# A change to a kernel

A Trainium2 kernel in Tile for eight cores. Each change is traced through the code before it is run; then its result is given, and at the end why.

## The inputs

From the reference program:

~~~python
kernel_name = 'mk_perceiver_d1_seqx_r4_ec94cd'
~~~

The reference program's inputs, by name, type and shape, before any split over the cores:

~~~text
x: bfloat16 [4, 64, 256]
ctx_1024: bfloat16 [4, 1024, 256]
L0_xattn_Wq: bfloat16 [256, 1024]
L0_xattn_Wk: bfloat16 [256, 1024]
L0_xattn_Wv: bfloat16 [256, 1024]
L0_xattn_Wo: bfloat16 [1024, 256]
L0_xattn_bo: bfloat16 [256]
L0_attn_Wq: bfloat16 [256, 256]
L0_attn_Wk: bfloat16 [256, 256]
L0_attn_Wv: bfloat16 [256, 256]
L0_attn_rel_bias_table: bfloat16 [1023, 16]
L0_attn_ln_gamma: bfloat16 [256]
L0_attn_ln_beta: bfloat16 [256]
L0_ffn_Wq: bfloat16 [16, 256, 16]
L0_ffn_Wk: bfloat16 [16, 256, 16]
L0_ffn_Wv: bfloat16 [16, 256, 16]
L0_ffn_gate_W: bfloat16 [256, 8]
L0_ffn_W1: bfloat16 [8, 256, 1024]
L0_ffn_b1: bfloat16 [8, 1024]
L0_ffn_W2: bfloat16 [8, 1024, 256]
L0_ffn_b2: bfloat16 [8, 256]
L0_ffn_ln1_g: bfloat16 [256]
L0_ffn_ln1_b: bfloat16 [256]
L0_ffn_ln2_g: bfloat16 [256]
L0_ffn_ln2_b: bfloat16 [256]
~~~

## The kernel

This version passes the check below.

~~~python
from concourse import mybir
import concourse.bass as bass
BF = mybir.dt.bfloat16
F = mybir.dt.float32
FR = mybir.dt.float32r
ACT = mybir.ActivationFunctionType
OP = mybir.AluOpType
AX = mybir.AxisListType
ET = mybir.EngineType
GROUPS = [list(range(8))]
def input_shard_spec():
    ab = ("core_a", "core_b")
    return {
        "x": (ab, None, None),
        "ctx_1024": (ab, None, None),
        "L0_xattn_Wq": (None, "hbm"),
        "L0_xattn_Wk": (None, "hbm"),
        "L0_xattn_Wv": (None, "hbm"),
        "L0_xattn_Wo": ("hbm", None),
    }
def kernel(tc, ins, outs):
    nc = tc.nc
    V, S, G, T = nc.vector, nc.scalar, nc.gpsimd, nc.tensor
    S.preload_act_table_set("natural_log_exp_and_others")
    with tc.sbuf_pool(name="w", bufs=1) as wp, tc.sbuf_pool(name="a", bufs=1) as ap_, tc.sbuf_pool(name="r", bufs=2) as rp, \
            tc.manual_schedule(engines={ET.PE, ET.Activation, ET.DVE, ET.SP}):
        def wt(shape, dt, name):
            return wp.tile(shape, dt, name=name)
        def at(shape, dt, name):
            return ap_.tile(shape, dt, name=name)
        def rt(shape, dt, name):
            return rp.tile(shape, dt, name=name)
        ld = nc.sync.dma_start
        x_sb = wt([64, 256], BF, "x_sb")
        ld(x_sb[:], ins["x"][0])
        wk = wt([128, 2, 512], BF, "wk")
        ld(wk[:], ins["L0_xattn_Wk"].rearrange("(k p) f -> p k f", p=128))
        wq = wt([128, 2, 512], BF, "wq")
        ld(wq[:], ins["L0_xattn_Wq"].rearrange("(k p) f -> p k f", p=128))
        cv = ins["ctx_1024"][0].rearrange("(t p) d -> p t d", p=128)
        ctx = []
        for q in range(2):
            c_ = wt([128, 4, 256], BF, f"ctx{q}")
            ld(c_[:], cv[:, 4 * q:4 * q + 4])
            ctx.append(c_)
        wv = wt([128, 2, 512], BF, "wv")
        ld(wv[:], ins["L0_xattn_Wv"].rearrange("(k p) f -> p k f", p=128))
        wo = wt([128, 4, 256], BF, "wo")
        ld(wo[:], ins["L0_xattn_Wo"].rearrange("(k p) f -> p k f", p=128))
        def bcast_row(name, nm, n=64):
            t = wt([n, 256], BF, nm)
            ld(t[:], bass.AP(tensor=ins[name], offset=0, ap=[[0, n], [1, 256]]))
            return t
        bo = bcast_row("L0_xattn_bo", "bo")
        waT = []
        for nm in ("q", "k", "v"):
            t = wt([128, 2, 256], BF, "wa" + nm)
            ld(t[:], ins["L0_attn_W" + nm].rearrange("(k p) f -> p k f", p=128))
            waT.append(t)
        brow = wt([64, 64, 16], BF, "brow")
        ld(brow[:].rearrange("p i h -> p (i h)"), bass.AP(tensor=ins["L0_attn_rel_bias_table"], offset=0, ap=[[16, 64], [1, 1024]]))
        ag, ab = bcast_row("L0_attn_ln_gamma", "ag"), bcast_row("L0_attn_ln_beta", "ab")
        wf = []
        for nm in ("q", "k", "v"):
            t = wt([128, 2, 16, 16], BF, "wf" + nm)
            for k in range(2):
                ld(t[:, k], ins["L0_ffn_W" + nm][:, k * 128:(k + 1) * 128, :].rearrange("h p f -> p h f"))
            wf.append(t)
        onesb = wt([128, 512], BF, "onesb")
        V.memset(onesb[:], 1.0)
        ones = wt([128, 128], F, "ones")
        V.memset(ones[:], 1.0)
        eps = wt([128, 1], F, "eps")
        V.memset(eps[:], 1e-5)
        zf = wt([128, 288], F, "zf")
        V.memset(zf[:], 0.0)
        idb = wt([128, 128], BF, "idb")
        G.affine_select(out=idb[:], in_=onesb[:, 0:128], pattern=[[-1, 128]], compare_op=OP.is_equal, fill=0.0, base=0, channel_multiplier=1)
        pv = nc.vector.partition_id()
        par = pv % 2
        pb = (pv // 2) * 2
        ps_ = nc.scalar.partition_id()
        spar = ps_ % 2
        def stats(src):
            n = src.shape[0]
            bn = rt([64, 6], F, "bn")
            V.bn_stats(bn[0:n], src)
            mv = rt([64, 2], F, "mv")
            V.bn_aggr(mv[0:n], bn[0:n])
            lv = rt([64, 1], F, "lv")
            S.activation(lv[0:n], mv[0:n, 1:2], ACT.Ln, bias=eps[0:n], scale=1.0)
            rs = rt([64, 1], F, "rs")
            S.activation(rs[0:n], lv[0:n], ACT.Exp, scale=-0.5)
            return mv[0:n, 0:1], rs[0:n]
        part = at([64, 256], F, "part")
        xb = at([64, 256], F, "xb")
        with tc.psum_pool(name="psS", bufs=2) as pS, tc.psum_pool(name="psT", bufs=2) as pT, tc.psum_pool(name="psM", bufs=1) as pM:
            scr = pS.tile([128, 1024], F, name="s")
            def warm(n, w=512):
                for i in range(n):
                    T.matmul(scr[:, 0:w], onesb[:, 0:128], onesb[:, 0:w], start=True, stop=True)
            warm(6)
            wkp = pT.tile([128, 4, 256], BF, name="t")
            for c in range(4):
                for k in range(2):
                    T.transpose(wkp[:, c, k * 128:(k + 1) * 128], wk[:, k, c * 128:(c + 1) * 128], idb[:])
            mu, rs = stats(x_sb[:])
            xn = at([64, 256], BF, "xn")
            V.tensor_scalar(xn[:], x_sb[:], mu, rs, op0=OP.subtract, op1=OP.mult)
            xnp = pT.tile([128, 2, 64], BF, name="t")
            for k in range(2):
                T.transpose(xnp[:, k], xn[:, k * 128:(k + 1) * 128], idb[0:64, 0:64])
            wkT = [at([128, 2, 256], BF, f"wkT{h}") for h in range(2)]
            S.copy(wkT[0][:], wkp[:, 0:2])
            xnT = at([128, 2, 64], BF, "xnT")
            V.tensor_copy(xnT[:], xnp[:])
            V.tensor_copy(wkT[1][:], wkp[:, 2:4])
            qp = pM.tile([128, 4, 64], F, name="m0")
            for c in range(4):
                for k in range(2):
                    T.matmul(qp[:, c], wq[:, k, c * 128:(c + 1) * 128], xnT[:, k], start=(k == 0), stop=(k == 1))
            qT = at([128, 4, 64], BF, "qT")
            S.activation(qT[:], qp[:], ACT.Copy, scale=0.125)
            warm(2)
            QT = [at([128, 2, 128], BF, f"QT{t}") for t in range(4)]
            Qp = [pS.tile([128, 4, 2, 2, 64], F, name="s")]
            def qk(t):
                pr, h = t // 2, t % 2
                for c in range(2):
                    for k in range(2):
                        T.matmul(Qp[0][:, t, k, c], wkT[h][64 * pr:64 * pr + 64, c, k * 128:(k + 1) * 128], qT[64 * pr:64 * pr + 64, 2 * h + c], start=True, stop=True)
            def qev(t, eng):
                eng(QT[t][:], Qp[0][:, t].rearrange("p k c i -> p k (c i)"))
            ctxT = [[at([128, 512], BF, f"ctxT{q}{k}") for k in range(2)] for q in range(2)]
            ctp = {}
            def ctx_tr(q):
                ps = pT.tile([128, 2, 4, 128], BF, name="t")
                for k in range(2):
                    for t in range(4):
                        T.transpose(ps[:, k, t], ctx[q][:, t, k * 128:(k + 1) * 128], idb[:])
                ctp[q] = ps
            def ctx_ev(q, k, eng):
                eng(ctxT[q][k][:], ctp[q][:, k].rearrange("p a b -> p (a b)"))
            sps, P, sm, Pn, PTp, PT = {}, {}, {}, {}, {}, {}
            def sim(t, q):
                if q == 0:
                    sps[t] = pS.tile([128, 1024], F, name="s")
                for k in range(2):
                    T.matmul(sps[t][:, q * 512:(q + 1) * 512], QT[t][:, k], ctxT[q][k][:], start=(k == 0), stop=(k == 1))
            def mxe(t):
                nm = rt([128, 1], F, "nm")
                V.tensor_reduce(nm[:], sps[t][:], axis=AX.X, op=OP.max, negate=True)
                P[t] = rt([128, 1024], BF, "P")
                sm[t] = rt([128, 1], F, "sm")
                S.activation(P[t][:], sps[t][:], ACT.Exp, bias=nm[:], scale=1.0, accum_out=sm[t][:])
            def norm(t):
                ri = rt([128, 1], F, "ri")
                V.reciprocal(ri[:], sm[t][:])
                Pn[t] = rt([128, 1024], BF, "Pn")
                V.tensor_scalar(Pn[t][:], P[t][:], ri[:], None, op0=OP.mult)
            def tr(t):
                PTp[t] = pT.tile([128, 8, 128], BF, name="t")
                for j in range(8):
                    T.transpose(PTp[t][:, j], Pn[t][:, j * 128:(j + 1) * 128], idb[:])
                PT[t] = [rt([128, 4, 128], BF, f"PT{q}") for q in range(2)]
            def pev(t, q):
                (S.copy if q else V.tensor_copy)(PT[t][q][:], PTp[t][:, 4 * q:4 * q + 4])
            ZT = [at([128, 2, 128], BF, f"ZT{t}") for t in range(4)]
            zps = {}
            def zmm(t):
                zps[t] = pM.tile([128, 2, 128], F, name=f"m{t % 2}")
                for j in range(8):
                    for k in range(2):
                        T.matmul(zps[t][:, k], ctx[j // 4][:, j % 4, k * 128:(k + 1) * 128], PT[t][j // 4][:, j % 4], start=(j == 0 and k == 0), stop=(j == 7), skip_group_check=True)
            oT = [at([128, 2, 64], BF, f"oT{h}") for h in range(2)]
            ops = {}
            def out(pr, h):
                t = 2 * pr + h
                for c in range(2):
                    hd = 2 * (2 * h + c) + pr
                    for k in range(2):
                        T.matmul(ops[0][64 * pr:64 * pr + 64, h, c], wv[:, k, hd * 64:(hd + 1) * 64], ZT[t][:, k, c * 64:c * 64 + 64], start=(k == 0), stop=(k == 1))
            qk(0)
            qk(1)
            ctx_tr(0)
            qk(2)
            qk(3)
            qev(0, V.tensor_copy)
            qev(1, S.copy)
            ctx_ev(0, 0, V.tensor_copy)
            ctx_ev(0, 1, S.copy)
            ctx_tr(1)
            warm(2)
            sim(0, 0)
            qev(2, V.tensor_copy)
            ctx_ev(1, 0, V.tensor_copy)
            ctx_ev(1, 1, S.copy)
            qev(3, S.copy)
            sim(0, 1)
            sim(1, 0)
            sim(1, 1)
            mxe(0)
            mxe(1)
            norm(0)
            tr(0)
            pev(0, 0)
            pev(0, 1)
            sim(2, 0)
            sim(2, 1)
            norm(1)
            tr(1)
            zmm(0)
            mxe(2)
            pev(1, 0)
            pev(1, 1)
            S.copy(ZT[0][:], zps[0][:])
            sim(3, 0)
            sim(3, 1)
            zmm(1)
            mxe(3)
            norm(2)
            tr(2)
            pev(2, 0)
            pev(2, 1)
            S.copy(ZT[1][:], zps[1][:])
            zmm(2)
            norm(3)
            tr(3)
            pev(3, 0)
            pev(3, 1)
            S.copy(ZT[2][:], zps[2][:])
            ops[0] = pS.tile([128, 2, 2, 64], F, name="s")
            out(0, 0)
            out(0, 1)
            out(1, 0)
            V.tensor_copy(oT[0][:], ops[0][:, 0])
            S.copy(oT[1][0:64], ops[0][0:64, 1])
            zmm(3)
            V.tensor_copy(ZT[3][:, 0], zps[3][:, 0])
            S.copy(ZT[3][:, 1], zps[3][:, 1])
            yp = pM.tile([64, 256], F, name="m0")
            for c in range(2):
                T.matmul(yp[:], oT[0][:, c], wo[:, c], start=(c == 0), stop=False)
            out(1, 1)
            V.tensor_copy(oT[1][64:128], ops[0][64:128, 1])
            for c in range(2):
                T.matmul(yp[:], oT[1][:, c], wo[:, 2 + c], start=False, stop=(c == 1))
            G.tensor_tensor(xb[:], x_sb[:], bo[:], op=OP.add)
            G.tensor_scalar(xb[:], xb[:], 0.5, None, op0=OP.mult)
            V.tensor_tensor(part[:], yp[:], xb[:], op=OP.add)
        every = at([64, 8, 256], F, "every")
        with tc.collective(replica_groups=GROUPS, shared_outs=[every[:]], sems=1) as cc:
            (recv,) = cc.sems
            inc = cc.remote_dma_broadcast_einops(every[:], part[:], remote_sem=recv, repeat="R p f -> S p R f")
            cc.wait_inc(recv, inc, acquire=[every[:]])
        W1 = [wt([128, 2, 1024], BF, f"W1_{e}") for e in range(8)]
        W2 = [wt([128, 8, 256], BF, f"W2_{e}") for e in range(8)]
        def ldW1(e):
            ld(W1[e][:], ins["L0_ffn_W1"][e].rearrange("(k p) f -> p k f", p=128))
        def ldW2(e):
            ld(W2[e][:], ins["L0_ffn_W2"][e].rearrange("(k p) f -> p k f", p=128))
        gate = wt([128, 2, 8], BF, "gate")
        ld(gate[:], ins["L0_ffn_gate_W"].rearrange("(k p) e -> p k e", p=128))
        g1, b1r = bcast_row("L0_ffn_ln1_g", "g1", 32), bcast_row("L0_ffn_ln1_b", "b1r", 32)
        g2, b2r = bcast_row("L0_ffn_ln2_g", "g2", 32), bcast_row("L0_ffn_ln2_b", "b2r", 32)
        eb1 = wt([16, 4, 128], BF, "eb1")
        ld(eb1[:], ins["L0_ffn_b1"].rearrange("(a b) (t p) -> (b t) a p", b=2, p=128))
        eb2 = wt([8, 256], BF, "eb2")
        ld(eb2[:], ins["L0_ffn_b2"][:, :])
        for e in range(2):
            ldW1(e)
        gdum = wt([1, 4], F, "gdum")
        ld(gdum[:], part[0:1, 0:4])
        for e in range(2, 8):
            ldW1(e)
        for e in range(8):
            ldW2(e)
        def asel(out, in_, pattern, base, cm, op=OP.is_equal, fill=0.0):
            G.affine_select(out=out, in_=in_, pattern=pattern, compare_op=op, fill=fill, base=base, channel_multiplier=cm)
        idf = wt([128, 128], F, "idf")
        asel(idf[:], ones[:], [[-1, 128]], 0, 1)
        idr = wt([128, 128], FR, "idr")
        G.tensor_copy(idr[:], idf[:])
        m4 = wt([128, 4], F, "m4")
        G.memset(m4[:], 0.0)
        for b in range(2):
            asel(m4[64 * b:64 * b + 64], ones[64 * b:64 * b + 64, 0:4], [[-16, 4]], 0, 1, op=OP.is_ge)
            asel(m4[64 * b:64 * b + 64], m4[64 * b:64 * b + 64], [[16, 4]], 15, -1, op=OP.is_ge)
        qzB, qzC, vblks = [], [], []
        for e in range(2):
            t = wt([128, 2, 64], FR, f"qzB{e}")
            G.tensor_copy(t[:].rearrange("p a b -> p (a b)"), zf[:, 0:128])
            qzB.append(t)
            t = wt([128, 4, 32], FR, f"qzC{e}")
            G.tensor_copy(t[:].rearrange("p a b -> p (a b)"), zf[:, 0:128])
            qzC.append(t)
        for st_ in range(2):
            vb = wt([128, 8, 2, 18], FR, f"vblk{st_}")
            G.tensor_copy(vb[:].rearrange("p a b c -> p (a b c)"), zf[:])
            for b in range(2):
                G.tensor_copy(vb[64 * b:64 * b + 64, :, b, 16:18], ones[64 * b:64 * b + 64, 0:16].rearrange("p (a b) -> p a b", a=8))
            vblks.append(vb)
        Bfr = wt([128, 8, 64], FR, "Bfr")
        arev = wt([64, 2, 64], BF, "arev")
        asel(arev[:], onesb[0:64, 0:128].rearrange("p (a b) -> p a b", a=2), [[0, 2], [1, 64]], -63, 1)
        WF = [t[:].rearrange("p k h f -> p k (h f)") for t in wf]
        negm2 = wt([128, 96], BF, "negm2")
        G.memset(negm2[:], 0.0)
        for b in range(4):
            asel(negm2[32 * b:32 * b + 32], negm2[32 * b:32 * b + 32], [[-1, 96]], 32, 1, op=OP.is_ge, fill=-1e30)
        sel16 = wt([16, 16, 32], BF, "sel16")
        asel(sel16[:], onesb[0:16].rearrange("p (a b) -> p a b", a=16), [[-1, 16], [0, 32]], 0, 1)
        sel2 = wt([8, 8, 32], BF, "sel2")
        asel(sel2[:], onesb[0:8, 0:256].rearrange("p (a b) -> p a b", a=8), [[-1, 8], [0, 32]], 0, 1)
        istk = wt([128, 32], FR, "istk")
        bm = wt([128, 4], F, "bm")
        for b in range(4):
            asel(istk[32 * b:32 * b + 32], ones[32 * b:32 * b + 32, 0:32], [[-1, 32]], 0, 1)
        asel(bm[:], ones[:, 0:4], [[-32, 4]], 0, 1, op=OP.is_ge)
        asel(bm[:], bm[:], [[32, 4]], 31, -1, op=OP.is_ge)
        with tc.psum_pool(name="psB", bufs=7) as pB, tc.psum_pool(name="psW", bufs=1) as pW:
            def pt(shape, dt=F):
                return pB.tile(shape, dt, name="b")
            scr = pW.tile([128, 512], F, name="scr")
            def warm(n, w=512):
                for i in range(n):
                    T.matmul(scr[:, 0:w], onesb[:, 0:128], onesb[:, 0:w], start=True, stop=True)
            WA = []
            for i, t in enumerate(waT):
                ps = pt([128, 2, 256], BF)
                for k in range(2):
                    for e in range(2):
                        T.transpose(ps[:, k, e * 128:(e + 1) * 128], t[:, e, k * 128:(k + 1) * 128], idb[:])
                w = wt([128, 2, 256], BF, f"WA{i}")
                S.copy(w[:], ps[:])
                WA.append(w[:])
            for q in range(2):
                ps = pt([128, 32, 16])
                T.matmul(ps[:].rearrange("p i h -> p (i h)"), arev[:].rearrange("p a b -> p (a b)"), brow[:, 32 * q:32 * q + 32].rearrange("p i h -> p (i h)"), start=True, stop=True)
                for b in range(2):
                    (S.copy if q else V.tensor_copy)(Bfr[64 * b:64 * b + 64, :, 32 * q:32 * q + 32], ps[64 * b:64 * b + 64].rearrange("p i (a b) -> p a b i", b=2)[:, :, b])
            warm(6)
            negm = wt([128, 64], BF, "negm")
            selp = wt([64, 32], FR, "selp")
            V.tensor_copy(negm[:], negm2[:, bass.ds(32 - 32 * par, 64)])
            V.tensor_copy(selp[:], idf[0:64, bass.ds(32 * par, 32)])
            x1 = at([64, 256], F, "x1")
            V.tensor_tensor(x1[:], every[:, bass.ds(pb, 1)].rearrange("p a f -> p (a f)"), every[:, bass.ds(pb + 1, 1)].rearrange("p a f -> p (a f)"), op=OP.add)
            def project(src, W, qz, own):
                ps = pt([128, 2, 64], FR)
                for k in range(2):
                    T.transpose(ps[:, k], src[:, k * 128:(k + 1) * 128], idr[0:64, 0:64])
                xh = rt([128, 2, 64], BF, "xh")
                V.tensor_copy(xh[:], ps[:])
                xl = rt([128, 2, 64], BF, "xl")
                V.tensor_tensor(xl[:], ps[:], xh[:], op=OP.subtract)
                kxs, kq = [], []
                for e in range(2):
                    kq.append(pt([128, 2, 64]))
                for w in (1, 0):
                    for e in range(2):
                        for x_ in (xh, xl):
                            for k in range(2):
                                T.matmul(kq[e][:, w], W[w][:, k, e * 128:(e + 1) * 128], x_[:, k], start=(k == 0 and x_ is xh), stop=(k == 1 and x_ is xl))
                for e in range(2):
                    kx = rt([128, 4, 64], FR, f"kx{e}")
                    V.tensor_tensor(kx[:], kq[e][:, 1].unsqueeze(1).broadcast_to([128, 4, 64]), m4[:].unsqueeze(2).broadcast_to([128, 4, 64]), op=OP.mult)
                    kxs.append(kx)
                    for s in range(2):
                        if own:
                            S.copy(qz[e][64 * s:64 * s + 64, 2 * e + s], kq[e][64 * s:64 * s + 64, 0, bass.ds(32 * spar, 32)])
                        else:
                            S.copy(qz[e][64 * s:64 * s + 64, s], kq[e][64 * s:64 * s + 64, 0])
                return kxs, (xh, xl)
            def values(xT, W, vblk):
                vp = pt([128, 256])
                for x_ in xT:
                    for k in range(2):
                        for b in range(2):
                            T.matmul(vp[64 * b:64 * b + 64], x_[:, k], W[2][:, k], start=(k == 0 and x_ is xT[0]), stop=(k == 1 and x_ is xT[1]))
                vv = vp[:].rearrange("p (a b f) -> p a b f", a=8, b=2)
                for b in range(2):
                    S.copy(vblk[64 * b:64 * b + 64, :, b, 0:16], vv[64 * b:64 * b + 64, :, b, :])
            def softmax_un(sp, n):
                m = rt([128, n], F, "mx")
                V.tensor_reduce(m[:], sp[:], axis=AX.X, op=OP.max)
                sc = rt([128, n, 64], F, "sc")
                V.tensor_tensor(sc[:], sp[:], m[:].unsqueeze(2).broadcast_to([128, n, 64]), op=OP.subtract)
                pe = rt([128, n * 64], FR, "pe")
                S.activation(pe[:], sc[:].rearrange("p a b -> p (a b)"), ACT.Exp, scale=0.0625)
                return pe
            def ln_apply(os_, n, gam, res, out):
                mu, rs = stats(os_)
                tmp = rt([64, 256], F, "lt")
                V.scalar_tensor_tensor(tmp[0:n], os_, mu, gam, op0=OP.subtract, op1=OP.mult)
                V.scalar_tensor_tensor(out, tmp[0:n], rs, res, op0=OP.mult, op1=OP.add)
            mu, rs = stats(x1[:])
            xn1 = at([64, 256], FR, "xn1")
            V.tensor_scalar(xn1[:], x1[:], mu, rs, op0=OP.subtract, op1=OP.mult)
            x1b = at([64, 256], F, "x1b")
            G.tensor_tensor(x1b[:], x1[:], ab[:], op=OP.add)
            kxs, xT = project(xn1, WA, qzB, False)
            sp = []
            for e in range(2):
                p = pt([128, 4, 64])
                T.matmul(p[:].rearrange("p a b -> p (a b)"), qzB[e][:].rearrange("p a b -> p (a b)"), kxs[e][:].rearrange("p a b -> p (a b)"), start=True, stop=True)
                sp.append(p)
            values(xT, WA, vblks[0])
            vblk = vblks[0]
            ob = pt([64, 8, 2, 18])
            for a in range(8):
                T.matmul(ob[:, a].rearrange("p b f -> p (b f)"), Bfr[:, a], vblk[:, a].rearrange("p b f -> p (b f)"), start=True, stop=True)
            pes = [softmax_un(sp[e], 4) for e in range(2)]
            obs = at([64, 16, 16], F, "obs")
            o = pt([64, 8, 2, 18])
            for e in range(2):
                tp = pt([128, 2, 128], FR)
                for c in range(2):
                    T.transpose(tp[:, c], pes[e][:, c * 128:(c + 1) * 128], idr[:])
                pT_ = rt([128, 2, 128], FR, "pT")
                (S.copy if e == 0 else V.tensor_copy)(pT_[:], tp[:])
                if e == 0:
                    S.copy(obs[:], ob[:].rearrange("p a b f -> p (a b) f")[:, :, 0:16])
                for s in range(2):
                    for c in range(2):
                        a = 4 * e + 2 * s + c
                        T.matmul(o[:, a].rearrange("p b f -> p (b f)"), pT_[:, c, s * 64:(s + 1) * 64], vblk[:, a].rearrange("p b f -> p (b f)"), start=True, stop=True)
            o16 = o[:].rearrange("p a b f -> p (a b) f")
            ri = at([64, 16], F, "riB")
            V.reciprocal(ri[:], o16[:, :, 16])
            os_ = at([64, 256], F, "osB")
            os3 = os_[:].rearrange("p (a b) -> p a b", a=16)
            V.tensor_tensor(os3, o16[:, :, 0:16], ri[:].unsqueeze(2).broadcast_to([64, 16, 16]), op=OP.mult)
            V.tensor_tensor(os3, os3, obs[:], op=OP.add)
            x2 = at([64, 256], F, "x2")
            ln_apply(os_[:], 64, ag[:], x1b[:], x2[:])
            mu, rs = stats(x2[:])
            xr = [at([64, 256], FR, f"xr{i}") for i in range(2)]
            n2 = xr[1]
            V.tensor_scalar(n2[:], x2[:], mu, rs, op0=OP.subtract, op1=OP.mult)
            G.tensor_copy(xr[0][:], x2[:])
        with tc.psum_pool(name="psC", bufs=4) as pB, tc.psum_pool(name="psH", bufs=1) as pH:
            def pt(shape, dt=F):
                return pB.tile(shape, dt, name="b")
            hps = [pH.tile([128, 2, 8, 32], F, name=f"h{i}") for i in range(4)]
            for i in range(4):
                T.matmul(hps[i][:].rearrange("p a b c -> p (a b c)"), eb1[:, i], sel16[:].rearrange("p a b -> p (a b)"), start=True, stop=False, skip_group_check=True)
            kxs, xT = project(n2, WF, qzC, True)
            sp = pt([128, 4, 64])
            spf = sp[:].rearrange("p a b -> p (a b)")
            T.matmul(sp[:], idb[:], negm[:].unsqueeze(1).broadcast_to([128, 4, 64]), start=True, stop=False)
            for e in range(2):
                T.matmul(spf, qzC[e][:].rearrange("p a b -> p (a b)"), kxs[e][:].rearrange("p a b -> p (a b)"), start=False, stop=(e == 1))
            vblk = vblks[1]
            values(xT, WF, vblk)
            pe = softmax_un(sp, 4)
            own = pt([32, 2, 256])
            for i in range(2):
                T.matmul(own[:, i], selp[:], xr[i][:], start=True, stop=True)
            owns = at([32, 2, 256], F, "owns")
            S.copy(owns[:], own[:])
            n2b = at([32, 256], F, "n2b")
            G.tensor_tensor(n2b[:], owns[:, 1], b1r[:], op=OP.add)
            xb2 = at([32, 256], F, "xb2")
            G.tensor_tensor(xb2[:], owns[:, 0], b2r[:], op=OP.add)
            o = pt([32, 8, 2, 18])
            tp = pt([128, 2, 128], FR)
            for c in range(2):
                T.transpose(tp[:, c], pe[:, c * 128:(c + 1) * 128], idr[:])
            pTs = [rt([128, 128], FR, f"pTc{c}") for c in range(2)]
            V.tensor_copy(pTs[0][:], tp[:, 0])
            S.copy(pTs[1][:], tp[:, 1])
            for c in range(2):
                for es in range(4):
                    a = 2 * es + c
                    T.matmul(o[:, a].rearrange("p b f -> p (b f)"), pTs[c][:, es * 32:(es + 1) * 32], vblk[:, a].rearrange("p b f -> p (b f)"), start=True, stop=True)
            o16 = o[:].rearrange("p a b f -> p (a b) f")
            ri = at([32, 16], F, "riC")
            V.reciprocal(ri[:], o16[:, :, 16])
            os_ = at([32, 256], F, "osC")
            V.tensor_tensor(os_[:].rearrange("p (a b) -> p a b", a=16), o16[:, :, 0:16], ri[:].unsqueeze(2).broadcast_to([32, 16, 16]), op=OP.mult)
            y = at([32, 256], F, "y")
            ln_apply(os_[:], 32, g1[:], n2b[:], y[:])
            xy = at([32, 256], F, "xy")
            G.tensor_tensor(xy[:], xb2[:], y[:], op=OP.add)
            yps = pt([128, 2, 32])
            for k in range(2):
                T.transpose(yps[:, k], y[:, k * 128:(k + 1) * 128], idf[0:32, 0:32])
            yT = at([128, 2, 4, 32], BF, "yT")
            V.tensor_copy(yT[:], yps[:].unsqueeze(2).broadcast_to([128, 2, 4, 32]))
            yTl = at([128, 2, 4, 32], BF, "yTl")
            V.tensor_tensor(yTl[:], yps[:].unsqueeze(2).broadcast_to([128, 2, 4, 32]), yT[:], op=OP.subtract)
            o2 = [pt([128, 256]) for g in range(2)]
            def gemm1(e):
                for t in range(8):
                    for k in range(2):
                        T.matmul(hps[e // 2][:, e % 2, t], W1[e][:, k, t * 128:(t + 1) * 128], yT[:, k, 0], start=False, stop=(k == 1 and t == 7 and e % 2 == 1), skip_group_check=True)
            hs = [at([128, 2, 8, 32], BF, f"hs{i}") for i in range(4)]
            def relu(i):
                if i % 2 == 0:
                    S.activation(hs[i][:], hps[i][:], ACT.Relu)
                else:
                    V.tensor_scalar(hs[i][:], hps[i][:], 0.0, None, op0=OP.max)
            def gemm2(g):
                for t in range(8):
                    for c in range(4):
                        e = 4 * g + c
                        T.matmul(o2[g][32 * c:32 * c + 32], hs[e // 2][:, e % 2, t], W2[e][:, t], start=False, stop=(t == 7), skip_group_check=True)
            for g in range(2):
                T.matmul(o2[g][:], sel2[:, 4 * g:4 * g + 4].rearrange("p a b -> p (a b)"), eb2[:], start=True, stop=False, skip_group_check=True)
            gemm1(0)
            lg = pt([128, 8])
            for y_ in (yT, yTl):
                for k in range(2):
                    T.matmul(lg[:], y_[:, k].rearrange("p a b -> p (a b)"), gate[:, k], start=(k == 0 and y_ is yT), stop=(k == 1 and y_ is yTl))
            gemm1(1)
            gemm1(2)
            gemm1(3)
            m8 = at([128, 8], F, "m8")
            ls = at([128, 8], F, "ls")
            V.tensor_copy(ls[:], lg[:])
            V.max(m8[:], ls[:])
            nm1 = at([128, 1], F, "nm1")
            V.tensor_scalar(nm1[:], m8[:, 0:1], -1.0, None, op0=OP.mult)
            ex = at([128, 8], F, "ex")
            S.activation(ex[:], ls[:], ACT.Exp, bias=nm1[:], scale=1.0)
            relu(0)
            gemm1(4)
            gemm1(5)
            wx = at([128, 2, 4], F, "wx")
            den = at([128, 1], F, "den")
            V.scalar_tensor_tensor(wx[:].rearrange("p a b -> p (a b)"), ls[:], m8[:, 1:2], ex[:], op0=OP.is_ge, op1=OP.mult, accum_out=den[:])
            relu(1)
            gemm2(0)
            gemm1(6)
            gemm1(7)
            rd = at([128, 1], F, "rd")
            V.reciprocal(rd[:], den[:])
            wm = at([128, 2, 4], F, "wm")
            V.tensor_tensor(wm[:], wx[:], bm[:].unsqueeze(1).broadcast_to([128, 2, 4]), op=OP.mult)
            wr = at([128, 2], F, "wr")
            V.tensor_reduce(wr[:], wm[:], axis=AX.X, op=OP.add)
            w2 = at([128, 2], F, "w2")
            V.tensor_scalar(w2[:], wr[:], rd[:], None, op0=OP.mult)
            relu(2)
            S.activation(hs[3][:, 0], hps[3][:, 0], ACT.Relu)
            V.tensor_scalar(hs[3][:, 1], hps[3][:, 1], 0.0, None, op0=OP.max)
            os2 = [at([128, 256], FR, f"os2{g}") for g in range(2)]
            S.activation(os2[0][:], o2[0][:], ACT.Identity, scale=w2[:, 0:1])
            gemm2(1)
            V.tensor_scalar(os2[1][:], o2[1][:], w2[:, 1:2], None, op0=OP.mult)
            fp = pt([32, 256])
            for g in range(2):
                T.matmul(fp[:], istk[:], os2[g][:], start=(g == 0), stop=(g == 1))
            fo = at([32, 256], BF, "fo")
            ln_apply(fp[:], 32, g2[:], xy[:], fo[:])
            ev3 = at([32, 8, 256], BF, "ev3")
            with tc.collective(replica_groups=GROUPS, shared_outs=[ev3[:]], sems=1) as cc:
                (recv,) = cc.sems
                inc = cc.remote_dma_broadcast_einops(ev3[:], fo[:], remote_sem=recv, repeat="R p f -> S p R f")
                cc.wait_inc(recv, inc, acquire=[ev3[:]])
            ld(outs[0].rearrange("b (u t) d -> t b u d", u=2), ev3[:].rearrange("p (b u) f -> p b u f", u=2))
~~~

## The check

Each version is built for the chip and then run in the instruction-level simulator with its race detector on. The run must end, and the outputs must be finite and agree with the reference within bounds. A version can fail by a data race, a semaphore race, a deadlock, NaN or inf, wrong values, a read of memory that it has not written, or a refusal by the build. The simulator fills memory that was never written with NaN and refuses most reads of bytes that still belong to an earlier tile. Tile gives a tile its slot at its first write; tiles of one tag take their slots in the order in which the code first writes them, while other ready work may be reordered; a deadlock over slots is found when the kernel is built. The race detector takes semaphore waits and drains, with what follows from them, as order. Queue order serves between TensorE's matmuls and transposes, except in the row-tile case below; on another engine it does not order a compute instruction's write after an earlier compute instruction's read, whatever the distance. It also counts as data races, when nothing orders them, two engines on one PSUM bank and 32-partition quadrant, reads included; two matmuls from different row tiles of one tiling mode into one bank and quadrant; and two Pool instructions in which different Q7 cores both read or both write the same 16 partitions, the cores being counted from each operand's start partition. A wait on an engine's compute instruction covers its earlier compute instructions. Most reads of SBUF or PSUM bytes last written under another tensor's name are refused, padding included.

## Change 1, to the kernel above

~~~diff
--- before.py
+++ after.py
@@ -81,10 +81,11 @@
         pb = (pv // 2) * 2
         ps_ = nc.scalar.partition_id()
         spar = ps_ % 2
-        def stats(src):
+        def stats(src, bn=None):
             n = src.shape[0]
-            bn = rt([64, 6], F, "bn")
-            V.bn_stats(bn[0:n], src)
+            if bn is None:
+                bn = rt([64, 6], F, "bn")
+                V.bn_stats(bn[0:n], src)
             mv = rt([64, 2], F, "mv")
             V.bn_aggr(mv[0:n], bn[0:n])
             lv = rt([64, 1], F, "lv")
@@ -94,53 +95,73 @@
             return mv[0:n, 0:1], rs[0:n]
         part = at([64, 256], F, "part")
         xb = at([64, 256], F, "xb")
-        with tc.psum_pool(name="psS", bufs=2) as pS, tc.psum_pool(name="psT", bufs=2) as pT, tc.psum_pool(name="psM", bufs=1) as pM:
-            scr = pS.tile([128, 1024], F, name="s")
+        QT = [at([128, 2, 128], BF, f"QT{t}") for t in range(4)]
+        ctxT = [[at([128, 512], BF, f"ctxT{q}{k}") for k in range(2)] for q in range(2)]
+        with tc.psum_pool(name="psU", bufs=8) as pU:
+            def ut(shape, dt=F):
+                return pU.tile(shape, dt, name="u")
+            scr = ut([128, 512])
             def warm(n, w=512):
                 for i in range(n):
                     T.matmul(scr[:, 0:w], onesb[:, 0:128], onesb[:, 0:w], start=True, stop=True)
             warm(6)
-            wkp = pT.tile([128, 4, 256], BF, name="t")
-            for c in range(4):
-                for k in range(2):
-                    T.transpose(wkp[:, c, k * 128:(k + 1) * 128], wk[:, k, c * 128:(c + 1) * 128], idb[:])
+            wkp = [ut([128, 2, 256], BF) for h in range(2)]
+            def wk_tr(h):
+                for c in range(2):
+                    for k in range(2):
+                        T.transpose(wkp[h][:, c, k * 128:(k + 1) * 128], wk[:, k, (2 * h + c) * 128:(2 * h + c + 1) * 128], idb[:])
+            wk_tr(0)
             mu, rs = stats(x_sb[:])
             xn = at([64, 256], BF, "xn")
             V.tensor_scalar(xn[:], x_sb[:], mu, rs, op0=OP.subtract, op1=OP.mult)
-            xnp = pT.tile([128, 2, 64], BF, name="t")
+            xnp = ut([128, 2, 64], BF)
             for k in range(2):
                 T.transpose(xnp[:, k], xn[:, k * 128:(k + 1) * 128], idb[0:64, 0:64])
+            wk_tr(1)
             wkT = [at([128, 2, 256], BF, f"wkT{h}") for h in range(2)]
-            S.copy(wkT[0][:], wkp[:, 0:2])
+            S.copy(wkT[0][:], wkp[0][:])
             xnT = at([128, 2, 64], BF, "xnT")
             V.tensor_copy(xnT[:], xnp[:])
-            V.tensor_copy(wkT[1][:], wkp[:, 2:4])
-            qp = pM.tile([128, 4, 64], F, name="m0")
+            V.tensor_copy(wkT[1][:], wkp[1][:])
+            qp = ut([128, 4, 64])
             for c in range(4):
                 for k in range(2):
                     T.matmul(qp[:, c], wq[:, k, c * 128:(c + 1) * 128], xnT[:, k], start=(k == 0), stop=(k == 1))
             qT = at([128, 4, 64], BF, "qT")
             S.activation(qT[:], qp[:], ACT.Copy, scale=0.125)
-            warm(2)
-            QT = [at([128, 2, 128], BF, f"QT{t}") for t in range(4)]
-            Qp = [pS.tile([128, 4, 2, 2, 64], F, name="s")]
+            warm(1)
+            Qp = [ut([128, 2, 2, 2, 64]) for pr in range(2)]
+            ctp = {}
             def qk(t):
                 pr, h = t // 2, t % 2
                 for c in range(2):
                     for k in range(2):
-                        T.matmul(Qp[0][:, t, k, c], wkT[h][64 * pr:64 * pr + 64, c, k * 128:(k + 1) * 128], qT[64 * pr:64 * pr + 64, 2 * h + c], start=True, stop=True)
+                        T.matmul(Qp[pr][:, h, k, c], wkT[h][64 * pr:64 * pr + 64, c, k * 128:(k + 1) * 128], qT[64 * pr:64 * pr + 64, 2 * h + c], start=True, stop=True)
             def qev(t, eng):
-                eng(QT[t][:], Qp[0][:, t].rearrange("p k c i -> p k (c i)"))
-            ctxT = [[at([128, 512], BF, f"ctxT{q}{k}") for k in range(2)] for q in range(2)]
-            ctp = {}
-            def ctx_tr(q):
-                ps = pT.tile([128, 2, 4, 128], BF, name="t")
-                for k in range(2):
-                    for t in range(4):
-                        T.transpose(ps[:, k, t], ctx[q][:, t, k * 128:(k + 1) * 128], idb[:])
-                ctp[q] = ps
+                eng(QT[t][:], Qp[t // 2][:, t % 2].rearrange("p k c i -> p k (c i)"))
+            def ctx_tr(q, k):
+                ctp[q, k] = ut([128, 4, 128], BF)
+                for t in range(4):
+                    T.transpose(ctp[q, k][:, t], ctx[q][:, t, k * 128:(k + 1) * 128], idb[:])
             def ctx_ev(q, k, eng):
-                eng(ctxT[q][k][:], ctp[q][:, k].rearrange("p a b -> p (a b)"))
+                eng(ctxT[q][k][:], ctp[q, k][:].rearrange("p a b -> p (a b)"))
+            qk(0)
+            qk(1)
+            ctx_tr(0, 0)
+            ctx_tr(0, 1)
+            qk(2)
+            qk(3)
+            ctx_tr(1, 0)
+            ctx_tr(1, 1)
+            qev(0, V.tensor_copy)
+            ctx_ev(0, 0, V.tensor_copy)
+            ctx_ev(0, 1, S.copy)
+            ctx_ev(1, 0, V.tensor_copy)
+            qev(1, S.copy)
+            ctx_ev(1, 1, S.copy)
+            qev(2, V.tensor_copy)
+            qev(3, V.tensor_copy)
+        with tc.psum_pool(name="psT", bufs=2) as pT, tc.psum_pool(name="psM", bufs=1) as pM, tc.psum_pool(name="psS", bufs=2) as pS:
             sps, P, sm, Pn, PTp, PT = {}, {}, {}, {}, {}, {}
             def sim(t, q):
                 if q == 0:
@@ -159,13 +180,13 @@
                 Pn[t] = rt([128, 1024], BF, "Pn")
                 V.tensor_scalar(Pn[t][:], P[t][:], ri[:], None, op0=OP.mult)
             def tr(t):
-                PTp[t] = pT.tile([128, 8, 128], BF, name="t")
+                PTp[t] = [pT.tile([128, 4, 128], BF, name="t") for q in range(2)]
                 for j in range(8):
-                    T.transpose(PTp[t][:, j], Pn[t][:, j * 128:(j + 1) * 128], idb[:])
+                    T.transpose(PTp[t][j // 4][:, j % 4], Pn[t][:, j * 128:(j + 1) * 128], idb[:])
                 PT[t] = [rt([128, 4, 128], BF, f"PT{q}") for q in range(2)]
             def pev(t, q):
-                (S.copy if q else V.tensor_copy)(PT[t][q][:], PTp[t][:, 4 * q:4 * q + 4])
-            ZT = [at([128, 2, 128], BF, f"ZT{t}") for t in range(4)]
+                (S.copy if q else V.tensor_copy)(PT[t][q][:], PTp[t][q][:])
+            ZT = [at([128, 2, 128], BF, f"ZT{t}") for t in range(3)]
             zps = {}
             def zmm(t):
                 zps[t] = pM.tile([128, 2, 128], F, name=f"m{t % 2}")
@@ -174,28 +195,12 @@
                         T.matmul(zps[t][:, k], ctx[j // 4][:, j % 4, k * 128:(k + 1) * 128], PT[t][j // 4][:, j % 4], start=(j == 0 and k == 0), stop=(j == 7), skip_group_check=True)
             oT = [at([128, 2, 64], BF, f"oT{h}") for h in range(2)]
             ops = {}
-            def out(pr, h):
-                t = 2 * pr + h
+            def out(pr, h, z):
                 for c in range(2):
                     hd = 2 * (2 * h + c) + pr
                     for k in range(2):
-                        T.matmul(ops[0][64 * pr:64 * pr + 64, h, c], wv[:, k, hd * 64:(hd + 1) * 64], ZT[t][:, k, c * 64:c * 64 + 64], start=(k == 0), stop=(k == 1))
-            qk(0)
-            qk(1)
-            ctx_tr(0)
-            qk(2)
-            qk(3)
-            qev(0, V.tensor_copy)
-            qev(1, S.copy)
-            ctx_ev(0, 0, V.tensor_copy)
-            ctx_ev(0, 1, S.copy)
-            ctx_tr(1)
-            warm(2)
+                        T.matmul(ops[0][64 * pr:64 * pr + 64, h, c], wv[:, k, hd * 64:(hd + 1) * 64], z(k)[:, c * 64:c * 64 + 64], start=(k == 0), stop=(k == 1))
             sim(0, 0)
-            qev(2, V.tensor_copy)
-            ctx_ev(1, 0, V.tensor_copy)
-            ctx_ev(1, 1, S.copy)
-            qev(3, S.copy)
             sim(0, 1)
             sim(1, 0)
             sim(1, 1)
@@ -203,45 +208,50 @@
             mxe(1)
             norm(0)
             tr(0)
-            pev(0, 0)
-            pev(0, 1)
             sim(2, 0)
             sim(2, 1)
             norm(1)
+            pev(0, 0)
+            pev(0, 1)
             tr(1)
-            zmm(0)
+            sim(3, 0)
+            sim(3, 1)
             mxe(2)
             pev(1, 0)
             pev(1, 1)
+            zmm(0)
+            mxe(3)
             S.copy(ZT[0][:], zps[0][:])
-            sim(3, 0)
-            sim(3, 1)
+            norm(2)
             zmm(1)
-            mxe(3)
-            norm(2)
             tr(2)
+            norm(3)
             pev(2, 0)
             pev(2, 1)
+            tr(3)
             S.copy(ZT[1][:], zps[1][:])
             zmm(2)
-            norm(3)
-            tr(3)
             pev(3, 0)
             pev(3, 1)
-            S.copy(ZT[2][:], zps[2][:])
             ops[0] = pS.tile([128, 2, 2, 64], F, name="s")
-            out(0, 0)
-            out(0, 1)
-            out(1, 0)
-            V.tensor_copy(oT[0][:], ops[0][:, 0])
+            z3 = [pM.tile([128, 128], F, name="m1"), pS.tile([128, 128], F, name="s")]
+            ZT3 = [at([128, 128], BF, f"ZT3{k}") for k in range(2)]
+            for k in range(2):
+                for j in range(8):
+                    T.matmul(z3[k][:], ctx[j // 4][:, j % 4, k * 128:(k + 1) * 128], PT[3][j // 4][:, j % 4], start=(j == 0), stop=(j == 7))
+                if k == 0:
+                    S.copy(ZT[2][:], zps[2][:])
+                    out(0, 0, lambda k: ZT[0][:, k])
+                    out(0, 1, lambda k: ZT[1][:, k])
+                    out(1, 0, lambda k: ZT[2][:, k])
+                    S.copy(ZT3[0][:], z3[0][:])
+            V.tensor_copy(ZT3[1][:], z3[1][:])
+            S.copy(oT[0][:], ops[0][:, 0])
             S.copy(oT[1][0:64], ops[0][0:64, 1])
-            zmm(3)
-            V.tensor_copy(ZT[3][:, 0], zps[3][:, 0])
-            S.copy(ZT[3][:, 1], zps[3][:, 1])
+            out(1, 1, lambda k: ZT3[k][:])
             yp = pM.tile([64, 256], F, name="m0")
             for c in range(2):
                 T.matmul(yp[:], oT[0][:, c], wo[:, c], start=(c == 0), stop=False)
-            out(1, 1)
             V.tensor_copy(oT[1][64:128], ops[0][64:128, 1])
             for c in range(2):
                 T.matmul(yp[:], oT[1][:, c], wo[:, 2 + c], start=False, stop=(c == 1))
@@ -340,13 +350,9 @@
                 for b in range(2):
                     (S.copy if q else V.tensor_copy)(Bfr[64 * b:64 * b + 64, :, 32 * q:32 * q + 32], ps[64 * b:64 * b + 64].rearrange("p i (a b) -> p a b i", b=2)[:, :, b])
             warm(6)
-            negm = wt([128, 64], BF, "negm")
-            selp = wt([64, 32], FR, "selp")
-            V.tensor_copy(negm[:], negm2[:, bass.ds(32 - 32 * par, 64)])
-            V.tensor_copy(selp[:], idf[0:64, bass.ds(32 * par, 32)])
             x1 = at([64, 256], F, "x1")
             V.tensor_tensor(x1[:], every[:, bass.ds(pb, 1)].rearrange("p a f -> p (a f)"), every[:, bass.ds(pb + 1, 1)].rearrange("p a f -> p (a f)"), op=OP.add)
-            def project(src, W, qz, own):
+            def project(src, W, qz, own, vblk):
                 ps = pt([128, 2, 64], FR)
                 for k in range(2):
                     T.transpose(ps[:, k], src[:, k * 128:(k + 1) * 128], idr[0:64, 0:64])
@@ -354,33 +360,31 @@
                 V.tensor_copy(xh[:], ps[:])
                 xl = rt([128, 2, 64], BF, "xl")
                 V.tensor_tensor(xl[:], ps[:], xh[:], op=OP.subtract)
-                kxs, kq = [], []
-                for e in range(2):
-                    kq.append(pt([128, 2, 64]))
-                for w in (1, 0):
+                kq = [[pt([128, 64]) for w in range(2)] for e in range(2)]
+                for x_ in (xh, xl):
                     for e in range(2):
-                        for x_ in (xh, xl):
+                        for w in (1, 0):
                             for k in range(2):
-                                T.matmul(kq[e][:, w], W[w][:, k, e * 128:(e + 1) * 128], x_[:, k], start=(k == 0 and x_ is xh), stop=(k == 1 and x_ is xl))
+                                T.matmul(kq[e][w][:], W[w][:, k, e * 128:(e + 1) * 128], x_[:, k], start=(k == 0 and x_ is xh), stop=(k == 1 and x_ is xl))
+                kxs = []
                 for e in range(2):
                     kx = rt([128, 4, 64], FR, f"kx{e}")
-                    V.tensor_tensor(kx[:], kq[e][:, 1].unsqueeze(1).broadcast_to([128, 4, 64]), m4[:].unsqueeze(2).broadcast_to([128, 4, 64]), op=OP.mult)
+                    V.tensor_tensor(kx[:], kq[e][1][:].unsqueeze(1).broadcast_to([128, 4, 64]), m4[:].unsqueeze(2).broadcast_to([128, 4, 64]), op=OP.mult)
                     kxs.append(kx)
                     for s in range(2):
                         if own:
-                            S.copy(qz[e][64 * s:64 * s + 64, 2 * e + s], kq[e][64 * s:64 * s + 64, 0, bass.ds(32 * spar, 32)])
+                            S.copy(qz[e][64 * s:64 * s + 64, 2 * e + s], kq[e][0][64 * s:64 * s + 64, bass.ds(32 * spar, 32)])
                         else:
-                            S.copy(qz[e][64 * s:64 * s + 64, s], kq[e][64 * s:64 * s + 64, 0])
-                return kxs, (xh, xl)
-            def values(xT, W, vblk):
+                            S.copy(qz[e][64 * s:64 * s + 64, s], kq[e][0][64 * s:64 * s + 64])
                 vp = pt([128, 256])
-                for x_ in xT:
+                for x_ in (xh, xl):
                     for k in range(2):
                         for b in range(2):
-                            T.matmul(vp[64 * b:64 * b + 64], x_[:, k], W[2][:, k], start=(k == 0 and x_ is xT[0]), stop=(k == 1 and x_ is xT[1]))
+                            T.matmul(vp[64 * b:64 * b + 64], x_[:, k], W[2][:, k], start=(k == 0 and x_ is xh), stop=(k == 1 and x_ is xl))
                 vv = vp[:].rearrange("p (a b f) -> p a b f", a=8, b=2)
                 for b in range(2):
                     S.copy(vblk[64 * b:64 * b + 64, :, b, 0:16], vv[64 * b:64 * b + 64, :, b, :])
+                return kxs
             def softmax_un(sp, n):
                 m = rt([128, n], F, "mx")
                 V.tensor_reduce(m[:], sp[:], axis=AX.X, op=OP.max)
@@ -389,51 +393,59 @@
                 pe = rt([128, n * 64], FR, "pe")
                 S.activation(pe[:], sc[:].rearrange("p a b -> p (a b)"), ACT.Exp, scale=0.0625)
                 return pe
-            def ln_apply(os_, n, gam, res, out):
-                mu, rs = stats(os_)
+            def ln_apply(os_, n, gam, res, out, bn=None):
+                mu, rs = stats(os_, bn)
                 tmp = rt([64, 256], F, "lt")
                 V.scalar_tensor_tensor(tmp[0:n], os_, mu, gam, op0=OP.subtract, op1=OP.mult)
                 V.scalar_tensor_tensor(out, tmp[0:n], rs, res, op0=OP.mult, op1=OP.add)
             mu, rs = stats(x1[:])
             xn1 = at([64, 256], FR, "xn1")
             V.tensor_scalar(xn1[:], x1[:], mu, rs, op0=OP.subtract, op1=OP.mult)
+            negm = wt([128, 64], BF, "negm")
+            selp = wt([64, 32], FR, "selp")
+            V.tensor_copy(negm[:], negm2[:, bass.ds(32 - 32 * par, 64)])
+            V.tensor_copy(selp[:], idf[0:64, bass.ds(32 * par, 32)])
             x1b = at([64, 256], F, "x1b")
             G.tensor_tensor(x1b[:], x1[:], ab[:], op=OP.add)
-            kxs, xT = project(xn1, WA, qzB, False)
+            vblk = vblks[0]
+            kxs = project(xn1, WA, qzB, False, vblk)
             sp = []
             for e in range(2):
                 p = pt([128, 4, 64])
                 T.matmul(p[:].rearrange("p a b -> p (a b)"), qzB[e][:].rearrange("p a b -> p (a b)"), kxs[e][:].rearrange("p a b -> p (a b)"), start=True, stop=True)
                 sp.append(p)
-            values(xT, WA, vblks[0])
-            vblk = vblks[0]
             ob = pt([64, 8, 2, 18])
             for a in range(8):
                 T.matmul(ob[:, a].rearrange("p b f -> p (b f)"), Bfr[:, a], vblk[:, a].rearrange("p b f -> p (b f)"), start=True, stop=True)
-            pes = [softmax_un(sp[e], 4) for e in range(2)]
             obs = at([64, 16, 16], F, "obs")
-            o = pt([64, 8, 2, 18])
+            pes = []
+            for e in range(2):
+                pes.append(softmax_un(sp[e], 4))
+                if e == 0:
+                    S.copy(obs[:], ob[:].rearrange("p a b f -> p (a b) f")[:, :, 0:16])
+            os_ = at([64, 256], F, "osB")
+            os3 = os_[:].rearrange("p (a b) -> p a b", a=16)
+            bn2 = at([64, 2, 6], F, "bn2")
             for e in range(2):
                 tp = pt([128, 2, 128], FR)
                 for c in range(2):
                     T.transpose(tp[:, c], pes[e][:, c * 128:(c + 1) * 128], idr[:])
                 pT_ = rt([128, 2, 128], FR, "pT")
-                (S.copy if e == 0 else V.tensor_copy)(pT_[:], tp[:])
-                if e == 0:
-                    S.copy(obs[:], ob[:].rearrange("p a b f -> p (a b) f")[:, :, 0:16])
+                (V.tensor_copy if e == 0 else S.copy)(pT_[:], tp[:])
+                o = pt([64, 4, 2, 18])
                 for s in range(2):
                     for c in range(2):
-                        a = 4 * e + 2 * s + c
-                        T.matmul(o[:, a].rearrange("p b f -> p (b f)"), pT_[:, c, s * 64:(s + 1) * 64], vblk[:, a].rearrange("p b f -> p (b f)"), start=True, stop=True)
-            o16 = o[:].rearrange("p a b f -> p (a b) f")
-            ri = at([64, 16], F, "riB")
-            V.reciprocal(ri[:], o16[:, :, 16])
-            os_ = at([64, 256], F, "osB")
-            os3 = os_[:].rearrange("p (a b) -> p a b", a=16)
-            V.tensor_tensor(os3, o16[:, :, 0:16], ri[:].unsqueeze(2).broadcast_to([64, 16, 16]), op=OP.mult)
-            V.tensor_tensor(os3, os3, obs[:], op=OP.add)
+                        a = 2 * s + c
+                        T.matmul(o[:, a].rearrange("p b f -> p (b f)"), pT_[:, c, s * 64:(s + 1) * 64], vblk[:, 4 * e + a].rearrange("p b f -> p (b f)"), start=True, stop=True)
+                o16 = o[:].rearrange("p a b f -> p (a b) f")
+                oh = os3[:, 8 * e:8 * e + 8]
+                ri = rt([64, 8], F, "riB")
+                V.reciprocal(ri[:], o16[:, :, 16])
+                V.tensor_tensor(oh, o16[:, :, 0:16], ri[:].unsqueeze(2).broadcast_to([64, 8, 16]), op=OP.mult)
+                V.tensor_tensor(oh, oh, obs[:, 8 * e:8 * e + 8], op=OP.add)
+                V.bn_stats(bn2[:, e], os_[:, 128 * e:128 * e + 128])
             x2 = at([64, 256], F, "x2")
-            ln_apply(os_[:], 64, ag[:], x1b[:], x2[:])
+            ln_apply(os_[:], 64, ag[:], x1b[:], x2[:], bn2)
             mu, rs = stats(x2[:])
             xr = [at([64, 256], FR, f"xr{i}") for i in range(2)]
             n2 = xr[1]
@@ -445,18 +457,17 @@
             hps = [pH.tile([128, 2, 8, 32], F, name=f"h{i}") for i in range(4)]
             for i in range(4):
                 T.matmul(hps[i][:].rearrange("p a b c -> p (a b c)"), eb1[:, i], sel16[:].rearrange("p a b -> p (a b)"), start=True, stop=False, skip_group_check=True)
-            kxs, xT = project(n2, WF, qzC, True)
+            vblk = vblks[1]
+            kxs = project(n2, WF, qzC, True, vblk)
             sp = pt([128, 4, 64])
             spf = sp[:].rearrange("p a b -> p (a b)")
             T.matmul(sp[:], idb[:], negm[:].unsqueeze(1).broadcast_to([128, 4, 64]), start=True, stop=False)
             for e in range(2):
                 T.matmul(spf, qzC[e][:].rearrange("p a b -> p (a b)"), kxs[e][:].rearrange("p a b -> p (a b)"), start=False, stop=(e == 1))
-            vblk = vblks[1]
-            values(xT, WF, vblk)
-            pe = softmax_un(sp, 4)
             own = pt([32, 2, 256])
             for i in range(2):
                 T.matmul(own[:, i], selp[:], xr[i][:], start=True, stop=True)
+            pe = softmax_un(sp, 4)
             owns = at([32, 2, 256], F, "owns")
             S.copy(owns[:], own[:])
             n2b = at([32, 256], F, "n2b")
@@ -464,12 +475,12 @@
             xb2 = at([32, 256], F, "xb2")
             G.tensor_tensor(xb2[:], owns[:, 0], b2r[:], op=OP.add)
             o = pt([32, 8, 2, 18])
-            tp = pt([128, 2, 128], FR)
+            tp = [pt([128, 128], FR) for c in range(2)]
             for c in range(2):
-                T.transpose(tp[:, c], pe[:, c * 128:(c + 1) * 128], idr[:])
+                T.transpose(tp[c][:], pe[:, c * 128:(c + 1) * 128], idr[:])
             pTs = [rt([128, 128], FR, f"pTc{c}") for c in range(2)]
-            V.tensor_copy(pTs[0][:], tp[:, 0])
-            S.copy(pTs[1][:], tp[:, 1])
+            V.tensor_copy(pTs[0][:], tp[0][:])
+            S.copy(pTs[1][:], tp[1][:])
             for c in range(2):
                 for es in range(4):
                     a = 2 * es + c
@@ -513,9 +524,10 @@
             for y_ in (yT, yTl):
                 for k in range(2):
                     T.matmul(lg[:], y_[:, k].rearrange("p a b -> p (a b)"), gate[:, k], start=(k == 0 and y_ is yT), stop=(k == 1 and y_ is yTl))
-            gemm1(1)
-            gemm1(2)
-            gemm1(3)
+            for e in range(1, 8):
+                gemm1(e)
+            gemm2(0)
+            gemm2(1)
             m8 = at([128, 8], F, "m8")
             ls = at([128, 8], F, "ls")
             V.tensor_copy(ls[:], lg[:])
@@ -525,15 +537,10 @@
             ex = at([128, 8], F, "ex")
             S.activation(ex[:], ls[:], ACT.Exp, bias=nm1[:], scale=1.0)
             relu(0)
-            gemm1(4)
-            gemm1(5)
             wx = at([128, 2, 4], F, "wx")
             den = at([128, 1], F, "den")
             V.scalar_tensor_tensor(wx[:].rearrange("p a b -> p (a b)"), ls[:], m8[:, 1:2], ex[:], op0=OP.is_ge, op1=OP.mult, accum_out=den[:])
             relu(1)
-            gemm2(0)
-            gemm1(6)
-            gemm1(7)
             rd = at([128, 1], F, "rd")
             V.reciprocal(rd[:], den[:])
             wm = at([128, 2, 4], F, "wm")
@@ -543,11 +550,9 @@
             w2 = at([128, 2], F, "w2")
             V.tensor_scalar(w2[:], wr[:], rd[:], None, op0=OP.mult)
             relu(2)
-            S.activation(hs[3][:, 0], hps[3][:, 0], ACT.Relu)
-            V.tensor_scalar(hs[3][:, 1], hps[3][:, 1], 0.0, None, op0=OP.max)
+            relu(3)
             os2 = [at([128, 256], FR, f"os2{g}") for g in range(2)]
             S.activation(os2[0][:], o2[0][:], ACT.Identity, scale=w2[:, 0:1])
-            gemm2(1)
             V.tensor_scalar(os2[1][:], o2[1][:], w2[:, 1:2], None, op0=OP.mult)
             fp = pt([32, 256])
             for g in range(2):
~~~

### Trace

1. Hunks, in order.
 - `stats(src, bn=None)`: an optional ready statistics tile replaces the `bn` tile.
 - The front stage leaves `psS`/`psT`/`psM` for a pool `psU`, tag `u`, 8 bufs. `wkp` splits in two, `Qp` in two by `pr`, and `ctp` in four.
 - The attention stage reopens `psT` (2), `psM` (m0, m1) and `psS` (2). `PTp` becomes two tiles per t; `z3` and `ZT3` replace `zps[3]`; `out` takes `z`; the sequence is reordered.
 - `negm` and `selp` move later. `project` takes `vblk`, makes four `kq` tiles and absorbs `values`.
 - Block B splits `o` by e, with `riB` in `rp` and a new `bn2`.
 - Block C splits `tp`, and `softmax_un` comes after `own`.
 - The expert part calls `gemm1(1..7)`, `gemm2(0)` and `gemm2(1)` in a row, ahead of every `relu`. `relu(3)` replaces the split halves.

2. `psU` slots. First writes run scr, wkp[0], xnp, wkp[1], qp, Qp[0], ctp00, ctp01, Qp[1], ctp10, ctp11: eleven tiles over eight slots. Does the ninth block? Qp[1], ctp10 and ctp11 need three freed slots, and three come free: scr's last use is `warm(1)`, earlier on PE; wkp[0] is freed by `S.copy(wkT[0][:], wkp[0][:])` and xnp by `V.tensor_copy(xnT[:], xnp[:])`. Both readers come earlier in the code and depend on nothing later. No cycle.

3. Banks in `psU`. Qp[pr] is 2*2*2*64 = 512 fp32, 2 KiB, one bank. `qk(0)` and `qk(1)` use rows 0:64 into Qp[0]; `qk(2)` and `qk(3)` use rows 64:128 into Qp[1]. Different row tiles thus never meet in one bank, which is what the Trainium skill's PSUM page asks for.

4. Attention stage, PSUM space: psT 2 banks, psM 2, psS two slots of 1024 fp32 = 4 banks; 8 in all. `tr(0)` takes both T slots; `tr(1)` needs `pev(0, 0)` and `pev(0, 1)`, written before it. `tr(2)` follows `pev(1, *)`, and `tr(3)` follows `pev(2, *)`.

5. Tag `s`: sps0, sps1, sps2, sps3, ops, z3[1]. sps2 needs `mxe(0)`, and sps3 needs `mxe(1)`, both earlier. ops is first written by `out(0, 0, ...)` in the k == 0 trip and needs `mxe(2)`; z3[1] is written at k == 1 and needs `mxe(3)`. Code order matches. Tag `m1`: zps[1], then z3[0], freed by `S.copy(ZT[1][:], zps[1][:])`. Tag `m0`: zps[0], zps[2], yp; yp needs `S.copy(ZT[2][:], zps[2][:])`, emitted at k == 0.

6. SBUF double buffers. P[2] needs `norm(0)` done and P[3] needs `norm(1)`; both stand earlier. Pn[2] needs `tr(0)`, Pn[3] needs `tr(1)`, PT[2] needs `zmm(0)`, PT[3] needs `zmm(1)`: all precede. The lambda `z(k)` gets its k as an argument, so there is no late-binding mistake. `out(1, 1, ...)` reads ZT3[0] and ZT3[1] after their two copies.

7. `project` with psC at 4 slots: ps, kq[0][1], kq[0][0], kq[1][1], then kq[1][0] as the fifth. It needs ps released by the `xl` subtract, which depends only on ps and xh. The xl trips come later on PE. vp then needs kq[0][1], read by `kx` of e = 0; sp needs kq[0][0], read by the two `S.copy` into qz. In the `own` case tp[0], tp[1] and o follow, with freed slots from kq[1][0], vp (its two copies) and sp (`softmax_un`). No cycle.

8. Are accumulations still sound with kq interleaved by x_? Each kq tile now has its own bank, so the start of one cannot clear the bits of another between its xh and xl passes. That follows from the zero region being one bank.

9. Block B split: at e = 1, a local 0..3, vblk index 4..7, `oh = os3[:, 8:16]`, obs 8:16. `bn_stats` covers columns 0:128 and 128:256, equal counts, and `bn_aggr` takes [64, 2, 6] of `bn2`, both halves written. Values agree with the earlier whole-row form.

10. Expert part. Where is `hs` written? Only in `relu(i)`: `S.activation(hs[i][:], hps[i][:], ACT.Relu)` for i even, and `V.tensor_scalar(hs[i][:], ...)` for i odd. Where is it read? In `gemm2`: `T.matmul(o2[g][32 * c:32 * c + 32], hs[e // 2][:, e % 2, t], W2[e][:, t], ...)`.

11. By hand in the new order. `gemm1(1)` to `gemm1(7)`, then `gemm2(0)`: t = 0, c = 0, e = 0 reads `hs[0][:, 0, 0]`; a middle trip, t = 4, c = 2, e = 2, reads `hs[1][:, 0, 4]`. `gemm2(1)` ends at t = 7, c = 3, e = 7 with `hs[3][:, 1, 7]`. `relu(0)` follows only after `S.activation(ex[:], ...)`; relu(1), relu(2), relu(3) later still. Could an earlier line fill `hs`? `hs = [at([128, 2, 8, 32], BF, ...)]` only names the tiles, and no memset or copy touches them.

12. Could Tile turn the order round, so that the matmul waits for the relu? Dependencies are taken from the access history as instructions are traced. When `gemm2(0)` is traced, hs has no writer, so no read-after-write edge exists; the later relu becomes a write after a read. `tc.manual_schedule` names PE, Activation and DVE, and nothing printed makes it bind a read to a future write. So PE multiplies bytes never written under `hs`.

13. Remaining places: `os2[0]` reads o2[0] after `gemm2`, in order. `relu(3)` reads hps[3] after `gemm1(7)`. `negm` and `selp` are written in block B, ahead of block C.

14. Weighing: slots, banks and indices hold throughout. The one fault is certain on every schedule: `gemm2` consumes `hs` before any relu writes it. The expected form is a read of unwritten memory, met at `gemm2(0)`. A build-time refusal, because the tile has no slot when read, or NaN on the way is a less likely face of the same fault.

Verdict before the run: it reads memory that it has not written, or goes out of bounds (chance of passing: 4 in 100).

### Result

The version read memory that it had not written, or went out of bounds.

~~~text
concourse.bass_interp.WorkerFailure: Worker process crashed during simulation: 1 (exit code 1), 2 (exit code 1), 3 (exit code 1), 4 (exit code 1), 5 (exit code 1), 6 (exit code 1), 7 (exit code 1), 8 (exit code 1)
Worker 1 raised RuntimeError: Attempt to read data for sbuf tensor hs0_919 (id: 186) accessed memory that's uninitialized
(The other workers' errors are in this exception's `raised`, and on stderr.)
~~~

## Trying a fix

Steps 10 to 12 found this fault. The message's `hs0_919` is `hs[0]`, the first operand of `gemm2(0)`. A repair must put `gemm2(0)` after `relu(1)` and `gemm2(1)` after `relu(3)`, since the second call reads `hs[2]` and `hs[3]`.

~~~diff
--- before.py
+++ after.py
@@ -527,6 +527,4 @@
             for e in range(1, 8):
                 gemm1(e)
-            gemm2(0)
-            gemm2(1)
             m8 = at([128, 8], F, "m8")
             ls = at([128, 8], F, "ls")
@@ -542,4 +540,5 @@
             V.scalar_tensor_tensor(wx[:].rearrange("p a b -> p (a b)"), ls[:], m8[:, 1:2], ex[:], op0=OP.is_ge, op1=OP.mult, accum_out=den[:])
             relu(1)
+            gemm2(0)
             rd = at([128, 1], F, "rd")
             V.reciprocal(rd[:], den[:])
@@ -552,4 +551,5 @@
             relu(2)
             relu(3)
+            gemm2(1)
             os2 = [at([128, 256], FR, f"os2{g}") for g in range(2)]
             S.activation(os2[0][:], o2[0][:], ACT.Identity, scale=w2[:, 0:1])
~~~

Each `hs` tile now has its writer traced before its reader, and each `o2` tile is complete before `os2` reads it. `gemm1(1)` to `gemm1(7)` stay in one run. No tile is added, and the slot order o2, o2, lg, fp stays. The remaining risk is a fault that the crash hid, in the tail or in the numbers from the split `bn_stats`; both read as sound. Chance of passing: 90 in 100.

The patched version passed the check.

The pass confirms that the values agree once each `gemm2` call follows its `relu` calls; the patched version was not run on a chip. The patch cures the fault and adds no extra order. It gives up only the part of the change that ran `gemm2(0)` and `gemm2(1)` straight after the `gemm1` loop. The printed code shows no other place to mend; no run tested the other hunks one at a time.

## Why change 1 failed

In straight code, with no dependency added by hand, a read waits for no writer traced after it; a relu traced afterwards can only become a write after a read. The rule is how Tile records dependencies, from the accesses traced so far; the message shows the read of the unwritten `hs[0]`. Before the change, `gemm2(0)` stood after `relu(1)`, and `gemm2(1)` after `relu(2)` and both halves of `hs[3]`. A chip would meet the fault too: by the code the matmul consumes whatever SBUF held, and the expert outputs would be wrong; not run.

The trace in hindsight. The forecast was right, and steps 10 to 12 decided it.

Step 12 lists PE, Activation and DVE for `tc.manual_schedule`; the code names SP as well, which changes nothing here. Step 7 leaves out `own`, the eighth tile of its tag, which takes the slot of kq[1][1] after `kx` of e = 1; this changes no finding. The patched version's pass bears out the trace's findings on slots, banks and indices.

The result settles the doubt in step 14 over a build refusal: the build finished and the simulator refused the read.

To carry over. When a change reorders calls in a Tile kernel, list for each read the writes whose values it needs and check that each of them is traced before that read, because a later write gives the read nothing to wait for.
